# A change to a kernel

A Trainium2 kernel in raw Bass. Each change is traced through the code before it is run; then its result is given, and at the end why.

## The inputs

From the reference program:

~~~python
kernel_name = 'mk_sandwich_d1_jaxref_r4_d56d23'
~~~

The reference program's inputs, by name, type and shape:

~~~text
L0_attn_x: float32 [4, 1024, 512]
L0_attn_Wq: float32 [512, 512]
L0_attn_Wk: float32 [512, 128]
L0_attn_Wv: float32 [512, 128]
L0_attn_Wo: float32 [512, 512]
L0_ffn_gate_w: float32 [64, 512]
L0_ffn_gate_up_proj: float32 [64, 512, 384]
L0_ffn_down_proj: float32 [64, 192, 512]
L0_ffn_shared_gate_w: float32 [384, 512]
L0_ffn_shared_up_w: float32 [384, 512]
L0_ffn_shared_down_w: float32 [512, 384]
~~~

## The kernel

This version passes the check below. Parts that the changes do not touch are left out, as marked.

~~~python
import numpy as np
import concourse.bass as bass
from concourse import mybir
from contextlib import ExitStack
NB, S, D = 4, 1024, 512
H, KVH, HD = 32, 8, 16
REP = H // KVH
P = 128
TT = S // P
NT = NB * TT
DC = D // P
NROT = H + KVH
NQK = NROT * HD
NQKV = NQK + KVH * HD
E, TOPK, CAP = 64, 6, 128
I, SI = 192, 384
IH = I // 2
SIC = SI // P
ROW = D + E + 1
TOKCOL = D + E
T = NB * S
EPS = 1e-5
NEG = -3.0e38
SROWS = 3 * HD
BROWS = SROWS + 2
ROWT = 64
HALF = 512
QPH = HALF // P
ONE = 2.0 ** 15
LEAST = 2.0 ** -100
SCALE_BITS = float(256 << 23)
UNSCALE = HD ** -0.5 / 16.0
def score_units():
    first, second = [], []
    for half, out in ((0, first), (1, second)):
        for kh in range(half + 1):
            for q in range(QPH * half, QPH * (half + 1)):
                w = min(HALF, (q + 1) * P - HALF * kh)
                if 2 * w <= HALF:
                    out += [(half, q, kh, w, (parity, parity + 2)) for parity in range(2)]
                else:
                    out += [(half, q, kh, w, (h,)) for h in range(REP)]
    return first, second
FIRST, SECOND = score_units()
UNITS = FIRST + SECOND
NU = len(UNITS)
NU0 = len(FIRST)
PUNITS = [(qh, kt, max(0, kt * P - qh * HALF)) for qh in range(2) for kt in range(QPH * (qh + 1))]
NP = len(PUNITS)
HALF1 = QPH
DIAG = [kt * P >= qh * HALF for qh, kt, _ in PUNITS]
NDIAG = sum(DIAG)
SLOTS = 4
BANKS = (0, 1, 7)
LAST_Q = TT - 1
# ... lines 56 to 68 left out
def stream_items():
    items = [("u", 0, u) for q in range(LAST_Q - 1, TT) for u in range(NU) if UNITS[u][1] == q]
    for g in range(KVH):
        follow = [("u", g + 1, u) for u in range(NU)] if g + 1 < KVH else []
        if follow:
            follow.insert(NU0 + 10, ("t0", g + 1))
        follow.insert(min(4, len(follow)) if g else 0, ("t1", g))
        items += follow
    return items
STACK_BANK = [4 + j % 2 for j in range(3 * (TT - 1))] + [6] * 3
EARLIER = []
EARLY = early_plan()
STREAM = stream_items()
BANK_OF, BEFORE, RANK = {}, {}, {}
_last, _turn = {}, 0
for _step, _item in EARLY + [(TT + 1, item) for item in STREAM]:
    _bank = 7
    if _step >= TT:
        _bank = BANKS[_turn % 3]
        _turn += 1
    BANK_OF[_item] = _bank
    BEFORE[_item] = _last.get(_bank)
    _last[_bank] = _item
    if _item[0] == "u":
        RANK[_item] = len(RANK)
PER_BATCH = len(RANK)
def plan_attention():
    LAT, DRAIN, ROWS = 0.06, 0.17, 2.1
    FAR = 1e9
    pe, act, pool = [], [], []
    now = {"pe": 0.0, "act": 0.5, "dve": 3.0, "pool": 2.0}
# ... lines 100 to 107 left out
    stackq = [0, 1, 2]
    st, ex, pv, scored, red, mask = {}, {}, {}, {}, {}, {}
    most, moved, freed, copied, turned = {("t0", 0): 0.0}, {}, {}, {}, {}
    rows = {("t0", 0): 0.0}
# ... lines 112 to 114 left out
    def before(key):
        g, i = key[0], key[1]
        return (g, i - 1) if i else (g - 1, NP - 1)
    def act_choices():
        out = []
        for j, at in turned.items():
            if j not in stacked:
                out.append((max(now["act"], at + LAT), 0, ("stack", j)))
        if expq and expq[0] in st:
            g, i, p = expq[0]
            at = st[expq[0]] + LAT
            n = NP * g + i - SLOTS
            if n >= 0 and p == 0:
                at = max(at, pv.get((n // NP, n % NP), FAR) + LAT)
            out.append((max(now["act"], at), 3, ("exp",) + expq[0]))
        if rawq:
            last = (rawq[0][0], HALF1 - 1 if rawq[0][1] == 0 else NP - 1)
            if last in pv:
                out.append((max(now["act"], pv[last] + LAT), 2, ("raw",) + rawq[0]))
        for item, at in moved.items():
            if item not in freed:
                out.append((max(now["act"], at + LAT), 1, ("max", item)))
        return [c for c in out if c[0] < FAR]
    def pool_choices():
        out = []
        if maskq and maskq[0] + (1,) in ex:
            out.append((max(now["pool"], ex[maskq[0] + (1,)] + LAT), 0, ("mask",) + maskq[0]))
        if finq:
            g, half = finq[0]
            unit = ("u", g, NU0 - 1 if half == 0 else NU - 1)
            if unit in red:
                out.append((max(now["pool"], red[unit] + LAT), 1, ("fin",) + finq[0]))
        if vq and (vq[0] - 2, NP - 1) in pv:
            out.append((max(now["pool"], pv[vq[0] - 2, NP - 1] + LAT), 2, ("v", vq[0])))
        return out
    def follow():
        while True:
            if redq and redq[0] in scored:
                item = redq.pop(0)
                w, heads = UNITS[item[2]][3:]
                now["dve"] = red[item] = max(now["dve"], scored[item] + LAT) + 0.065 + len(heads) * w / 960
                if item[2] == NU - 1:
                    now["dve"] = red[item] = now["dve"] + 0.3
                continue
            choices = act_choices()
            if choices:
                at, _, what = min(choices)
                act.append(what)
                if what[0] == "exp":
                    expq.pop(0)
                    now["act"] = ex[what[1:]] = at + 0.172 + 2 * (HALF - PUNITS[what[2]][2]) / 1200
                elif what[0] == "raw":
                    rawq.pop(0)
                    now["act"] = copied[what[1:]] = at + 0.6
                elif what[0] == "stack":
                    now["act"] = stacked[what[1]] = at + 1.02
                else:
                    now["act"] = freed[what[1]] = at + 0.27
                    rows[what[1]] = now["act"] + ROWS
                continue
            choices = pool_choices()
            if choices:
                at, _, what = min(choices)
                pool.append(what)
                if what[0] == "mask":
                    maskq.pop(0)
                    now["pool"] = mask[what[1:]] = at + 0.64
                elif what[0] == "fin":
                    finq.pop(0)
                    now["pool"] = at + 0.9
# ... lines 185 to 190 left out
    def bank_free(item):
        occupant = held[BANK_OF[item]]
        if occupant is None:
            return 0.0
        return (red if occupant[0] == "u" else freed).get(occupant, FAR) + LAT
    def can_score(item):
        if UNITS[item[2]][1] < LAST_Q or item[1] > 0:
            return 0.0
        return stacked.get(2, FAR) + LAT
    while stq or pvq or ring or stackq:
        follow()
        choices = []
        if stackq:
            j = stackq[0]
            at = 2.0 if j == 0 else stacked.get(j - 1, FAR) + LAT
            choices.append((max(now["pe"], at), 0, "stack"))
        if ring:
            item = ring[0]
            at = max(now["pe"], bank_free(item))
            if item[0] == "u":
                at = max(at, can_score(item))
                choices.append((at, 2, "one"))
            else:
                choices.append((max(at, most.get(item, FAR) + LAT), 1, "max"))
        if stq:
            g, i, p = stq[0]
            at = now["pe"]
            if g or i:
                at = max(at, ex.get(before(stq[0]) + (p,), FAR) + LAT)
            if p == 0 and i in (0, HALF1):
                at = max(at, rows.get(("t1" if i else "t0", g), FAR) + LAT)
            choices.append((at, 3, "st"))
        if pvq:
            g, i = pvq[0]
            at = max(now["pe"], ex.get((g, i, 1), FAR) + LAT)
            if DIAG[i]:
                at = max(at, mask.get((g, i), FAR) + LAT)
            if i == 0:
                at = max(at, vcopy.get(g, FAR) + LAT)
                at = max(at, copied.get((g - 1, 1), FAR) + LAT if g else stacked.get(2, FAR) + LAT)
            if i == HALF1:
                at = max(at, copied.get((g, 0), FAR) + LAT)
            choices.append((at, 4, "pv"))
        at, _, what = min(choices)
        if what == "stack":
            j = stackq.pop(0)
            now["pe"] = at + 0.61
            turned[j] = now["pe"] + DRAIN
            pe.append(("stack", j))
        elif what == "st":
            key = stq.pop(0)
            now["pe"] = at + (HALF - PUNITS[key[1]][2]) / 2400 + 0.006
            st[key] = now["pe"] + DRAIN
            pe.append(("st",) + key)
        elif what == "pv":
            key = pvq.pop(0)
            now["pe"] = at + 0.18 + (HALF - PUNITS[key[1]][2]) / 600 + 0.01
            pv[key] = now["pe"] + DRAIN
            pe.append(("pv",) + key)
        else:
            items = tuple(ring.pop(0) for _ in range(1))
            if what == "max":
                now["pe"] = at + 0.06
                moved[items[0]] = now["pe"] + DRAIN
            else:
                half, q, kh, w, heads = UNITS[items[0][2]]
                now["pe"] = at + len(heads) * (w / 2400 + 0.004 + (0.086 if q // QPH == kh else 0))
            for item in items:
                scored[item] = now["pe"] + DRAIN
                held[BANK_OF[item]] = item
            pe.append(("ring", items))
    follow()
    return pe, act, pool
PE_ORDER, ACT_ORDER, POOL_ORDER = plan_attention()
def program(nc, x, w_qkv, w_o, gate_w, w_gu, w_dn, sh_gu, sh_dn, rope_c, rope_s, out, x1_d, acc_d, acc2_d, disp_d):
    f32, bf16, f16 = mybir.dt.float32, mybir.dt.bfloat16, mybir.dt.float16
    i32, u32 = mybir.dt.int32, mybir.dt.uint32
    ALU, AX, ACT = mybir.AluOpType, mybir.AxisListType.X, mybir.ActivationFunctionType
    ctx = ExitStack()
    with ctx:
        def sb(name, shape, dt, where=ctx):
            return where.enter_context(nc.sbuf_tensor(name, shape, dt))
        def sem(name):
            return ctx.enter_context(nc.semaphore(name))
        id_f = sb("id_f", [P, P], f32)
        minus_half = sb("minus_half", [P, TT], f32)
        id_h = sb("id_h", [P, P], f16)
        ps = ctx.enter_context(nc.psum_tensor("ps", [P, 8, 512], f32))
        psh = [ps[:, k, :].bitcast(f16) for k in range(8)]
        att = ExitStack()
        wqkv_sb = sb("wqkv_sb", [P, DC, NQKV], f32, att)
        wo_sb = sb("wo_sb", [P, DC, D], f32, att)
        gw_sb = sb("gw_sb", [P, DC, E], f32, att)
        shgu_sb = sb("shgu_sb", [P, DC, 2 * SI], f32, att)
        shdn_sb = sb("shdn_sb", [P, SIC, D], f32, att)
        ropec_sb = sb("ropec_sb", [P, TT, HD], f32, att)
        ropes_sb = sb("ropes_sb", [P, TT, HD], f32, att)
        sel = sb("sel", [P, 2, P], bf16, att)
        above = sb("above", [P, P + ROWT], bf16, att)
        wmax = sb("wmax", [P, 2], f32, att)
        wtop = sb("wtop", [2, 1], f32, att)
        wdiag = sb("wdiag", [2, 2], f32, att)
        wpow = sb("wpow", [P, 2], f32, att)
        wscale = sb("wscale", [P, 2], f32, att)
        unscale = sb("unscale", [P, 1], f32, att)
        stk_q = [sb(f"stk_q{k}", [P, H, 4, HD], f16, att) for k in range(2)]
        stk_k = [sb(f"stk_k{k}", [P, KVH, 2, 4, HD], f16, att) for k in range(2)]
        before = sb("before", [P, P], bf16, att)
        ones_b = sb("ones_b", [P, P], bf16, att)
        iota_e = sb("iota_e", [P, E], f32, att)
        blank = sb("blank", [P, ROW], f32, att)
        tok = sb("tok", [P, 1], f32, att)
        kT = sb("kT", [P, KVH, S], f16, att)
        v_all = sb("v_all", [P, TT, KVH, HD], f32, att)
        v_ones = [sb(f"v_ones{k}", [P, TT, 32], f32, att) for k in range(2)]
        raw = sb("raw", [P, KVH, S], f32, att)
        rmax = sb("rmax", [P, 48], f32, att)
        nm = sb("nm", [P, 16], f32, att)
        mb = [sb(f"mb{k}", [P, 32], f16, att) for k in range(2)]
        mT = [sb(f"mT{k}", [32, P], f16, att) for k in range(2)]
# ... lines 311 to 319 left out
        qa = ExitStack()
        qT = sb("qT", [P, 2, H // 2, HALF], f16, qa)
        wa = ExitStack()
        xT = [sb(f"xT{k}", [P, DC, P], f32, wa) for k in range(2)]
# ... lines 324 to 327 left out
        wa = ExitStack()
        pr = [sb(f"pr{k}", [P, REP, HALF], f32, wa) for k in range(SLOTS)]
        wa.close()
        qa.close()
# ... lines 332 to 362 left out
        last = ExitStack()
# ... lines 364 to 374 left out
        XT = NT // (E // 4)
        ex.close()
        fi = ExitStack()
        FT = 2
        FB = 6
# ... lines 380 to 402 left out
        sc_done, sc_reduced = sem("sc_done"), sem("sc_reduced")
# ... lines 404 to 432 left out
        ENGINES, PHASES = 5, 2
        def wait_apart(eng, s, value):
            eng.wait_ge(s, value)
            eng.sem_inc(waits_passed, 1)
        def end_phase(eng, b, phase):
            eng.drain().then_inc(phase_end, 1)
            wait_apart(eng, phase_end, (b * PHASES + phase + 1) * ENGINES)
        def end_late_phase(eng, k):
            eng.drain().then_inc(phase_end, 1)
            eng.wait_ge(phase_end, (NB * PHASES + k + 1) * ENGINES)
# ... lines 443 to 448 left out
        def _(sp):
# ... lines 450 to 454 left out
            def load_x(b, t):
                sp.dma_start(xin[t % 2][:], x_t[bass.ds(TT * b + t, 1)].squeeze(0)).then_inc(x_in[t % 2], 16)
            with sp.Fori(0, NB) as b:
# ... lines 458 to 460 left out
                def rows(g, half):
                    gg = KVH * b + g
                    sp.wait_ge(maxT_copied, 2 * gg + half + 1)
                    for part in range(2):
                        for parity in range(2):
                            row = ROWT * parity + SROWS + part
                            sp.dma_start(qT[row:row + 1, half, bass.ds(2 * g, 2), :],
                                         mT[half][16 * part + 8 * parity:16 * part + 8 * parity + 8, :]).then_inc(max_rows[half], 16)
                rows(0, 0)
                blank_rows = disp_d.rearrange("(g e p) c -> g p e c", g=KVH, p=P)
                def clear(g):
                    sp.dma_start(acc2_t[bass.ds(TT * b + g, 1)].squeeze(0), blank[:, 0:D]).then_inc(acc_blank, 16)
                    with sp.If(b < 1):
                        sp.dma_start(blank_rows[bass.ds(g, 1)].squeeze(0),
                                     blank[:].unsqueeze(1).broadcast_to((P, E // KVH, ROW))).then_inc(disp_blank, 16)
# ... lines 476 to 505 left out
            def load_weights(e, k):
                sp.dma_start(gu_sb[k][:], w_gu[bass.ds(e, 1)].squeeze(0)).then_inc(ew_in[k], 16)
                sp.dma_start(dn_sb[k][:], w_dn[bass.ds(e, 1)].squeeze(0)).then_inc(ew_in[k], 16)
            def load_rows(e, k):
                sp.dma_start(gx[k][:], disp_d[bass.ds(CAP * e, CAP)]).then_inc(gx_in[k], 16)
            def load_x1(i):
                sp.dma_start(x1_all[:, bass.ds(XT * i, XT), :],
                             x1_t[bass.ds(XT * i, XT)].rearrange("n p d -> p n d")).then_inc(x1_back, 16)
# ... lines 514 to 529 left out
            def load_f(j, k):
                sp.dma_start(fy[k][:], acc_f[j]).then_inc(f_in[k], 16)
                sp.dma_start(fz[k][:], acc2_f[j]).then_inc(f_in[k], 16)
# ... lines 533 to 543 left out
        def _(pe):
# ... lines 545 to 548 left out
            pe.matmul(ps[:, 7, 0:2], v_ones[0][0:2, 0:4, :].rearrange("p t c -> p (t c)"), wdiag[:],
                      start=True, stop=True).then_inc(wmax_spread, 1)
            pe.wait_ge(scale_ready, 1)
            XTB = 6
            def bank2(k):
                return ps[:, 2 * k:2 * k + 2, :].rearrange("p a n -> p (a n)")
            with pe.Fori(0, NB) as b:
                def x_transpose(t):
                    n = TT * b + t
                    pe.wait_ge(xn_ready, n + 1)
                    if t >= 1:
                        pe.wait_ge(xt_copied, n)
                    for c in range(DC):
                        last = pe.transpose(ps[:, XTB, c * P:(c + 1) * P], xn[t % 2][:, c * P:(c + 1) * P], id_f[:])
                    last.then_inc(xt_done, 1)
                def qkv_chunk(t, c):
                    n = TT * b + t
                    acc = bank2(t % 2)
                    if c == 0:
                        pe.wait_ge(xt_copied, n + 1)
                        if t >= 2:
                            pe.wait_ge(qkv_read, n - 1)
                    pe.matmul(acc[:, 0:512], xT[t % 2][:, c, :], wqkv_sb[:, c, 0:512], start=c == 0, stop=c == DC - 1)
                    last = pe.matmul(acc[:, 512:NQKV], xT[t % 2][:, c, :], wqkv_sb[:, c, 512:NQKV],
                                     start=c == 0, stop=c == DC - 1)
                    if c == DC - 1:
                        last.then_inc(qkv_done, 1)
                def stack_transpose(t, j):
# ... lines 577 to 579 left out
                    if t == TT - 1:
                        pe.wait_ge(stack_copied, 3 * n + j)
                    elif 3 * t + j >= 2:
                        pe.wait_ge(stack_copied, 3 * n + j - 1)
                    bank = psh[STACK_BANK[3 * t + j]]
                    for i in range(8):
                        if j < 2:
                            src = stk_q[t % 2][:, 16 * j + 2 * i:16 * j + 2 * i + 2, :, :].rearrange("p h k d -> p (h k d)")
                        else:
                            src = stk_k[t % 2][:, i, :, :, :].rearrange("p r k d -> p (r k d)")
                        last = pe.transpose(bank[:, i * P:(i + 1) * P], src, id_h[:])
                    last.then_inc(stack_done, 1)
                def free_bank(item):
                    held = BEFORE[item]
                    if held is None:
                        if BANK_OF[item] < 2:
                            pe.wait_ge(qkv_read, TT * b + TT - 1)
                    elif held[0] == "u":
                        pe.wait_ge(sc_reduced, PER_BATCH * b + RANK[held] + 1)
                    else:
                        pe.wait_ge(maxT_copied, 2 * (KVH * b + held[1]) + (held[0] == "t1") + 1)
                def score_units(items):
                    g = items[0][1]
                    for k in range(len(UNITS[items[0][2]][4])):
                        stage = []
                        for item in items:
                            half, q, kh, w, heads = UNITS[item[2]]
                            h = heads[k]
                            r = ROWT * (h % 2)
                            o = ps[:, BANK_OF[item], k * w:(k + 1) * w]
                            diag = q // QPH == kh
                            last = pe.matmul(o, qT[r:r + SROWS, half, 2 * g + h // 2, q % QPH * P:(q % QPH + 1) * P],
                                             kT[r:r + SROWS, g, kh * HALF:kh * HALF + w], start=True, stop=not diag)
                            if diag:
                                stage.append((o, r, w))
                            elif k == len(heads) - 1:
                                last.then_inc(sc_done, 1)
                        for o, r, w in stage:
                            pe.matmul(o[:, w - P:w], sel[r:r + ROWT, 0, :], above[r:r + ROWT, r:r + P],
                                      start=False, stop=False)
                        for o, r, w in stage:
                            last = pe.matmul(o[:, w - ROWT:w], sel[r:r + ROWT, 1, :], above[r:r + ROWT, r:r + ROWT],
                                             start=False, stop=True)
                            if k == len(heads) - 1:
                                last.then_inc(sc_done, 1)
                def max_transpose(item, bank):
                    half = int(item[0] == "t1")
                    pe.wait_ge(max_ready, 2 * (KVH * b + item[1]) + half + 1)
                    pe.transpose(psh[bank][0:32, 0:P], mb[half][:], id_h[:]).then_inc(maxT_done, 1)
                def ring(items):
                    for item in items:
                        free_bank(item)
                        if item[0] == "u" and item[1] == 0:
                            pe.wait_ge(stack_copied, 3 * (TT * b + UNITS[item[2]][1] + 1))
                    if items[0][0] == "u":
                        score_units(items)
                    else:
                        max_transpose(items[0], BANK_OF[items[0]])
                x_transpose(0)
                for s in range(TT + 1):
                    early = [item for step, item in EARLY if step == s]
                    for c in range(DC):
                        if s < TT:
                            qkv_chunk(s, c)
                        if s >= 2 and c < 3:
                            stack_transpose(s - 2, c)
# ... lines 646 to 651 left out
                def outputs(g, i):
# ... lines 653 to 664 left out
                    for h in range(REP):
                        last = pe.matmul(ps[32 * h:32 * h + 32, 6, c0:HALF], v_ones[g % 2][:, kt, :],
                                         pr[i % SLOTS][:, h, 0:HALF - c0], start=kt == 0,
                                         stop=kt == QPH * (qh + 1) - 1)
                    last.then_inc(pv_done, 1)
                def scores_transposed(g, i, pair):
# ... lines 671 to 676 left out
                    if i >= 1 or g >= 1:
                        pe.wait_ge(exp_done, 2 * NP * gg + 2 * i + pair - 1)
                    elif pair == 0:
                        pe.wait_ge(qkv_read, TT * (b + 1))
                    else:
                        pe.wait_ge(stack_copied, 3 * TT * (b + 1) - 3)
                    for h in range(2):
                        r = ROWT * h
                        last = pe.matmul(ps[:, 2 + 2 * pair + h, 0:HALF - c0],
                                         kT[r:r + BROWS, g, kt * P:(kt + 1) * P],
                                         qT[r:r + BROWS, qh, 2 * g + pair, c0:HALF],
                                         start=True, stop=True)
                    last.then_inc(st_done, 1)
                for what in PE_ORDER:
                    if what[0] == "stack":
                        stack_transpose(TT - 1, what[1])
                    elif what[0] == "st":
                        scores_transposed(*what[1:])
                    elif what[0] == "pv":
                        outputs(*what[1:])
                    else:
# ... lines 698 to 700 left out
                for s in range(TT + 3):
# ... lines 702 to 732 left out
                    if 0 <= t < TT:
                        pe.wait_ge(pick_ready, TT * b + t + 1)
                        pe.matmul(ps[:, 6, E:2 * E], before[:], pick[:], start=True, stop=False)
                        pe.matmul(ps[:, 6, E:2 * E], ones_b[:], taken[:], start=False, stop=True).then_inc(pos_done, 1)
                    t = s - 1
                    if 0 <= t < TT:
# ... lines 739 to 787 left out
            end_late_phase(pe, 0)
            def expert(i, k, skip_first=False, last_one=False):
                e = 4 * i + k
                gu = ps[:, 1 + k % 2, 0:2 * I]
                def half_gate_up(c0):
                    for c in range(c0, c0 + 2):
                        last = pe.matmul(gu, gxT[k % 2][:, c, :], gu_sb[k][:, c, :], start=c == 0, stop=c == DC - 1)
                    return last
# ... lines 796 to 810 left out
            def hidden_transpose(e, k2):
                pe.wait_ge(eh_ready, e + 1)
                for c in range(2):
                    last = pe.transpose(ps[0:IH, 3, c * P:(c + 1) * P], eh[k2][:, c * IH:(c + 1) * IH], id_f[:])
                last.then_inc(eht_done, 1)
            def down(e, k):
                pe.wait_ge(ehT_copied, e + 1)
                if not (isinstance(e, int) and e < 2):
                    pe.wait_ge(eo_ready, e - 1)
                for c in range(2):
                    last = pe.matmul(ps[:, 4 + k % 2, :], ehT[k % 2][:, c, :], dn_sb[k][:, c, :], start=c == 0, stop=c == 1)
                last.then_inc(edn_done, 1)
# ... lines 823 to 838 left out
        def _(act):
# ... lines 840 to 850 left out
            with act.Fori(0, NB) as b:
                def copy_xT(t):
                    act.wait_ge(xt_done, TT * b + t + 1)
                    act.activation(xT[t % 2][:].rearrange("p c j -> p (c j)"), ps[:, 6, :], ACT.Copy).then_inc(xt_copied, 1)
                def copy_stack(t, j):
                    n = TT * b + t
                    act.wait_ge(stack_done, 3 * n + j + 1)
                    src = psh[STACK_BANK[3 * t + j]].rearrange("p (h j) -> p h j", j=P)
                    dst = (qT[:, t // QPH, 8 * j:8 * j + 8, t % QPH * P:(t % QPH + 1) * P] if j < 2 else kT[:, :, t * P:(t + 1) * P])
                    act.activation(dst, src, ACT.Copy).then_inc(stack_copied, 1)
                def highs(t):
                    n = TT * b + t
                    k = t % 2
                    act.wait_ge(rot_ready, n + 1)
                    if t >= 2:
                        act.wait_ge(stack_done, 3 * (n - 1))
                    act.activation(stk_q[k][:, :, 0:3:2, :],
                                   rot[k][:, 0:H, :].unsqueeze(2).broadcast_to((P, H, 2, HD)), ACT.Copy)
                    act.activation(stk_k[k][:].rearrange("p g r k d -> p (g r) (k d)")[:, :, 0:2 * HD],
                                   rot[k][:, H:NROT, :].unsqueeze(2).broadcast_to((P, KVH, 4, HD)),
                                   ACT.Copy).then_inc(high_ready, 1)
                def copy_maxT(item):
                    half = int(item[0] == "t1")
                    act.wait_ge(maxT_done, 2 * (KVH * b + item[1]) + half + 1)
                    act.activation(mT[half][:], psh[BANK_OF[item]][0:32, 0:P], ACT.Copy).then_inc(maxT_copied, 1)
                copy_xT(0)
                for s in range(TT + 1):
# ... lines 878 to 899 left out
                def copy_outputs(g, half):
                    gg = KVH * b + g
                    act.wait_ge(pv_done, NP * gg + (HALF1 if half == 0 else NP))
                    act.activation(raw[:, g, half * HALF:(half + 1) * HALF],
                                   ps[:, 6, :], ACT.Copy).then_inc(pv_copied, 1)
                def exponentials(g, i, pair):
                    gg = KVH * b + g
                    c0 = PUNITS[i][2]
                    act.wait_ge(st_done, 2 * NP * gg + 2 * i + pair + 1)
                    if pair == 0 and NP * g + i >= SLOTS:
                        act.wait_ge(pv_done, NP * gg + i - SLOTS + 1)
                    act.activation(pr[i % SLOTS][:, 2 * pair:2 * pair + 2, 0:HALF - c0],
                                   ps[:, 2 + 2 * pair:4 + 2 * pair, 0:HALF - c0], ACT.Exp,
                                   scale=factor).then_inc(exp_done, 1)
# ... lines 914 to 961 left out
            def copy_rowsT(e, k):
                act.wait_ge(gxt_done, e + 1)
                act.activation(gxT[k % 2][:].rearrange("p c j -> p (c j)"), ps[:, 0, :], ACT.Copy).then_inc(gxT_copied, 1)
            def expert(e, k, skip_first=False, last_one=False):
                if not last_one:
                    copy_rowsT(e + 1, k + 1)
                if not skip_first:
                    hiddenT(e - 1, k - 1)
                act.wait_ge(egu_done, e + 1)
                if not skip_first:
                    act.wait_ge(eh_ready, e)
                act.activation(esg[:], ps[:, 1 + k % 2, 0:I], ACT.Silu).then_inc(esg_ready, 1)
            def hiddenT(e, k):
                act.wait_ge(eht_done, e + 1)
                act.activation(ehT[k % 2][:].rearrange("p c j -> p (c j)"), ps[0:IH, 3, 0:2 * P], ACT.Copy).then_inc(ehT_copied, 1)
# ... lines 977 to 988 left out
        def _(dve):
# ... lines 990 to 994 left out
            def stats(b, t):
                n = TT * b + t
                k = t % 2
                dve.wait_ge(x_in[k], 16 * ((TT // 2) * b + t // 2 + 1))
                dve.bn_stats(st6[:, k, :], xin[k][:])
                dve.drain()
                dve.bn_aggr(mv[:, k, :], st6[:, k, :])
                dve.drain()
                dve.tensor_scalar(vr[:, k:k + 1], mv[:, k, 1:2], EPS, None, ALU.add).then_inc(var_ready, 1)
            def normalise(b, t):
                n = TT * b + t
                k = t % 2
                dve.wait_ge(rstd_ready, n + 1)
                if t >= 2:
                    dve.wait_ge(xt_done, n - 1)
                dve.tensor_scalar(xn[k][:], xin[k][:], mv[:, k, 0:1], rstd[:, k:k + 1],
                                  ALU.subtract, ALU.mult).then_inc(xn_ready, 1)
# ... lines 1012 to 1016 left out
            for j, w in qk_w:
                last = dve.tensor_reduce(wmax[:, j:j + 1], w, mybir.AxisListType.XY, ALU.max, apply_absolute_value=True)
            last.then_inc(wmax_ready, 1)
            dve.wait_ge(wmaxT_done, 1)
            dve.tensor_reduce(wtop[:], ps[0:2, 7, 0:P], AX, ALU.max)
            dve.drain()
            dve.tensor_scalar(wdiag[:], id_f[0:2, 0:2], wtop[:], None, ALU.mult).then_inc(wtop_ready, 1)
            dve.wait_ge(wmax_spread, 1)
            dve.tensor_scalar(wpow[:], ps[:, 7, 0:2], LEAST, None, ALU.max)
            dve.drain()
            dve.tensor_scalar(wpow[:].bitcast(i32), wpow[:].bitcast(i32), 0x7F800000, None, ALU.bitwise_and)
            dve.drain()
            dve.tensor_scalar(wscale[:].bitcast(i32), wpow[:].bitcast(i32), -1.0, SCALE_BITS, ALU.mult, ALU.add)
            dve.scalar_tensor_tensor(unscale[:], wpow[:, 0:1], UNSCALE, wpow[:, 1:2], ALU.mult, ALU.mult)
            dve.drain()
# ... lines 1032 to 1034 left out
            with dve.Fori(0, NB) as b:
                def rotate(t):
                    n = TT * b + t
                    k = t % 2
                    dve.wait_ge(qkv_done, n + 1)
                    acc = ps[:, 2 * k:2 * k + 2, :].rearrange("p a n -> p (a n)")
                    qk = acc[:, 0:NQK].rearrange("p (h d) -> p h d", d=HD)
                    qk2 = acc[:, 0:NQK].rearrange("p (h d two) -> p h d two", d=HD // 2, two=2)
                    cos = ropec_sb[:, t, :].unsqueeze(1).broadcast_to((P, NROT, HD))
                    sn = ropes_sb[:, t, 0:HD // 2].unsqueeze(1).broadcast_to((P, NROT, HD // 2))
                    sp_ = ropes_sb[:, t, HD // 2:HD].unsqueeze(1).broadcast_to((P, NROT, HD // 2))
                    rb2 = rot_b[:].rearrange("p h (d two) -> p h d two", two=2)
                    dve.tensor_tensor(rot_a[:], qk, cos, ALU.mult)
                    dve.tensor_tensor(rb2[:, :, :, 0], qk2[:, :, :, 1], sn, ALU.mult)
                    dve.tensor_tensor(rb2[:, :, :, 1], qk2[:, :, :, 0], sp_, ALU.mult)
                    dve.tensor_copy(v_all[:, t, :, :], acc[:, NQK:NQKV].rearrange("p (h d) -> p h d", d=HD)).then_inc(qkv_read, 1)
                    dve.drain()
                    if t >= 2:
                        dve.wait_ge(low_ready, n - 1)
                        dve.wait_ge(stack_done, 3 * (n - 1))
                    dve.tensor_tensor(rot[k][:], rot_a[:], rot_b[:], ALU.add).then_inc(rot_ready, 1)
                def reduce_unit(item):
                    half, q, kh, w, heads = UNITS[item[2]]
                    dve.wait_ge(sc_done, PER_BATCH * b + RANK[item] + 1)
                    n = len(heads)
                    if item[1] and item[2] in (0, NU0):
                        dve.wait_ge(max_ready, 2 * (KVH * b + item[1]) - 1 + (item[2] == NU0))
                    base = 16 * (half + kh)
                    dst = rmax[:, base:base + 16].rearrange("p (r h q) -> p r h q", r=2, q=QPH)
                    dve.tensor_reduce(dst[:, heads[0] % 2, heads[0] // 2:heads[0] // 2 + n, q % QPH],
                                      ps[:, BANK_OF[item], 0:n * w].rearrange("p (h k) -> p h k", k=w),
                                      AX, ALU.max).then_inc(sc_reduced, 1)
                    if item[2] == NU - 1:
                        dve.drain()
                        dve.tensor_tensor(rmax[:, 16:32], rmax[:, 16:32], rmax[:, 32:48], ALU.max).then_inc(parts_joined, 1)
                for s in range(TT + 1):
                    if 1 <= s and s + 1 < TT:
                        normalise(b, s + 1)
                    if 1 <= s <= TT:
                        rotate(s - 1)
                    if s + 2 < TT:
                        stats(b, s + 2)
                    for step, item in EARLY:
                        if step == s and item[0] == "u":
                            reduce_unit(item)
                for item in STREAM:
                    if item[0] == "u":
                        reduce_unit(item)
                end_phase(dve, b, 0)
                def layer_stats(src, t, j, inc):
                    dve.bn_stats(cst6[:, j, :], src)
                    dve.drain()
                    dve.bn_aggr(cmv[:, j, :], cst6[:, j, :])
                    dve.drain()
                    dve.tensor_scalar(cvr[:, j:j + 1], cmv[:, j, 1:2], EPS, None, ALU.add).then_inc(inc, 1)
                for s in range(TT + 3):
                    t = s
# ... lines 1092 to 1102 left out
                    if 0 <= t < TT:
                        n = TT * b + t
                        dve.wait_ge(pos_done, n + 1)
                        dve.tensor_tensor(ohpos[:], onehot[:], ps[:, 6, E:2 * E].unsqueeze(1).broadcast_to((P, TOPK, E)), ALU.mult)
                        dve.tensor_tensor(taken[:], taken[:], pick[:], ALU.add)
                        dve.drain()
                        dve.tensor_reduce(posk[:], ohpos[:], AX, ALU.add)
                        dve.drain()
                        dve.tensor_scalar(over[:], posk[:], float(CAP), float(E * CAP), ALU.is_ge, ALU.mult)
                        dve.scalar_tensor_tensor(slotf[:], idxf[:], float(CAP), posk[:], ALU.mult, ALU.add)
                        dve.drain()
                        dve.tensor_tensor(slot_i[:, t % 4, :], slotf[:], over[:], ALU.add).then_inc(slot_ready, 1)
                    t = s - 1
                    if 0 <= t < TT:
# ... lines 1117 to 1125 left out
                    if 0 <= t < TT:
                        n = TT * b + t
                        dve.wait_ge(rt_done, n + 1)
                        if t >= 1:
                            dve.wait_ge(pexp_ready, n)
                        dve.tensor_reduce(nmax[:], ps[:, 6, 0:E], AX, ALU.max, negate=True).then_inc(nmax_ready, 1)
                    t = s - 1
                    if 0 <= t < TT:
# ... lines 1134 to 1137 left out
                    if 0 <= t < TT:
# ... lines 1139 to 1154 left out
                        with nc.allow_low_precision("a sum of zeros and at most one 1"):
                            dve.tensor_reduce(pick[:], onehot[:].rearrange("p k e -> p e k"), AX, ALU.add).then_inc(pick_ready, 1)
                    t = s - 1
                    if 0 <= t < TT:
# ... lines 1159 to 1163 left out
                        dve.tensor_scalar(x2[t % 4][:, 0:D], x1[t % 2][:], cmv[:, 1, 0:1], crs[:, 1:2],
                                          ALU.subtract, ALU.mult).then_inc(x2_ready, 1)
                        dve.tensor_scalar(tok[:], tok[:], float(P), None, ALU.add)
                    t = s - 2
                    if 0 <= t < TT:
# ... lines 1169 to 1181 left out
            def gated(e, k):
                dve.wait_ge(esg_ready, e + 1)
                gu = ps[:, 1 + k % 2, :]
                dve.tensor_tensor(eh[k % 2][:], gu[:, I:2 * I], esg[:], ALU.mult).then_inc(eh_ready, 1)
            def scaled_at(i, k, first=False):
                e = 4 * i + k
                dve.wait_ge(edn_done, e + 1)
                if not first:
                    dve.wait_ge(added[k % 2], 16 * (2 * i + k // 2 - 1))
                dve.tensor_copy(etok[k][:], gx[k][:, TOKCOL:TOKCOL + 1].bitcast(i32))
                dve.tensor_scalar(eo[k][:], ps[:, 4 + k % 2, :], gx[k][:, bass.ds(D + e, 1)], None,
                                  ALU.mult).then_inc(eo_ready, 1)
            gated(0, 0)
            for k in range(1, 4):
                gated(k, k)
                scaled_at(0, k - 1, first=True)
            gated(4, 0)
            scaled_at(0, 3, first=True)
            for k in range(1, 4):
                gated(4 + k, k)
# ... lines 1202 to 1212 left out
            def f_stats(j):
                k = j % 2
                fb = fy[j % FB]
                dve.wait_ge(f_in[j % FB], 32 * (j // FB + 1))
                dve.tensor_tensor(fb[:], fb[:], fz[j % FB][:], ALU.add)
                dve.drain()
                for f in range(FT):
                    dve.bn_stats(fst[:, k, f, :], fb[:, f, :])
                dve.drain()
                for f in range(FT):
                    dve.bn_aggr(fmv[:, k, f, :], fst[:, k, f, :])
                dve.drain()
                dve.tensor_scalar(fvr[:, k, :], fmv[:, k, :, 1], EPS, None, ALU.add).then_inc(fvar_ready, 1)
            f_stats(0)
            for j in range(fin):
                k = j % 2
                if j + 1 < fin:
                    f_stats(j + 1)
                dve.wait_ge(frs_ready, j + 1)
                for f in range(FT):
                    last = dve.tensor_scalar(fy[j % FB][:, f, :], fy[j % FB][:, f, :], fmv[:, k, f, 0:1], frs[:, k, f:f + 1],
                                             ALU.subtract, ALU.mult)
                last.then_inc(fn_ready, 1)
        @block.gpsimd
        def _(pool):
            for m in (id_h, id_f):
                pool.memset(m[:], 0.0)
            pool.memset(minus_half[:], -0.5)
            pool.memset(sel[:], 0.0)
            pool.memset(above[:], 0.0)
            pool.memset(before[:], 0.0)
            pool.memset(ones_b[:], 1.0)
            for k in range(2):
                pool.memset(v_ones[k][:], 1.0)
            pool.memset(blank[:], 0.0)
            pool.iota(tok[:], pattern=[[0, 1]], base=0, channel_multiplier=1, allow_small_or_imprecise_dtypes=True)
            pool.iota(iota_e[:], pattern=[[1, E]], base=0, channel_multiplier=0, allow_small_or_imprecise_dtypes=True)
            pool.drain()
            for m in (id_h, id_f):
                pool.affine_select(out=m[:], in_=m[:], compare_op=ALU.not_equal, fill=1.0, base=0,
                                   pattern=[[-1, P]], channel_multiplier=1)
            for k in range(2):
                part = sel[:, k, ROWT * k:ROWT * k + ROWT]
                for base in (0, -ROWT):
                    pool.affine_select(out=part, in_=part, compare_op=ALU.not_equal, fill=1.0, base=base,
                                       pattern=[[-1, ROWT]], channel_multiplier=1)
                    pool.drain()
            pool.affine_select(out=above[:], in_=above[:], compare_op=ALU.is_ge, fill=NEG, base=0,
                               pattern=[[-1, P + ROWT]], channel_multiplier=1)
            pool.affine_select(out=before[:], in_=before[:], compare_op=ALU.is_ge, fill=1.0, base=0,
                               pattern=[[-1, P]], channel_multiplier=1)
            pool.iota(blank[:, TOKCOL:TOKCOL + 1].bitcast(i32), pattern=[[0, 1]], base=T, channel_multiplier=1)
            pool.drain().then_inc(const_ready, 1)
            def power(b, t):
                n = TT * b + t
                k = t % 2
                pool.wait_ge(var_ready, n + 1)
                pool.tensor_tensor(rstd[:, k:k + 1], vr[:, k:k + 1], minus_half[:, 0:1], ALU.pow).then_inc(rstd_ready, 1)
            power(0, 0)
            power(0, 1)
            with pool.Fori(0, NB) as b:
                def lows(t):
                    n = TT * b + t
                    k = t % 2
                    pool.wait_ge(high_ready, n + 1)
                    pool.tensor_tensor(stk_q[k][:, :, 1, :], rot[k][:, 0:H, :], stk_q[k][:, :, 0, :], ALU.subtract)
                    pool.tensor_tensor(stk_k[k][:, :, :, 2, :], rot[k][:, H:NROT, :].unsqueeze(2).broadcast_to((P, KVH, 2, HD)),
                                       stk_k[k][:, :, :, 0, :], ALU.subtract).then_inc(low_ready, 1)
                def finish_half(g, half):
                    gg = KVH * b + g
                    if half == 0:
                        wait_apart(pool, sc_reduced, PER_BATCH * b + RANK["u", g, NU0 - 1] + 1)
                    else:
                        wait_apart(pool, parts_joined, gg + 1)
# ... lines 1287 to 1301 left out
                def copy_v(g):
                    pool.tensor_copy(v_ones[g % 2][:, :, 0:HD], v_all[:, :, g, :]).then_inc(v_ready, 1)
                def mask(g, i):
                    wait_apart(pool, exp_done, 2 * NP * (KVH * b + g) + 2 * i + 2)
                    tile = pr[i % SLOTS][:, :, 0:P]
                    pool.affine_select(out=tile, in_=tile, compare_op=ALU.is_ge, fill=0.0, base=0,
                                       pattern=[[0, REP], [1, P]], channel_multiplier=-1).then_inc(masked, 1)
                wait_apart(pool, qkv_read, TT * (b + 1))
                copy_v(0)
                copy_v(1)
                for what in POOL_ORDER:
                    if what[0] == "mask":
                        mask(*what[1:])
                    elif what[0] == "fin":
                        finish_half(*what[1:])
                    else:
# ... lines 1318 to 1321 left out
                for s in range(TT + 3):
                    t = s - 1
                    if 0 <= t < TT:
# ... lines 1325 to 1330 left out
                        if t >= 2:
                            pool.wait_ge(x1_out[k], 16 * (TT // 2 * b + t // 2 + 1))
                            pool.wait_ge(x2_ready, n - 1)
                        pool.tensor_tensor(x1[k][:], un[:], xres[k][:], ALU.add).then_inc(x1_ready, 1)
                        pool.wait_ge(cvar_ready, 2 * n + 2)
                        pool.tensor_tensor(crs[:, 1:2], cvr[:, 1:2], minus_half[:, 0:1], ALU.pow).then_inc(crs_ready, 1)
# ... lines 1337 to 1343 left out
                    if 0 <= t < TT:
                        n = TT * b + t
                        wait_apart(pool, slot_ready, n + 1)
                        for k in range(TOPK):
                            pool.indirect_dma_start(
                                out=disp_d, out_offset=bass.IndirectOffsetOnAxis(ap=slot_i[:, t % 4, k:k + 1], axis=0),
                                in_=x2[t % 4][:], in_offset=None, bounds_check=E * CAP - 1,
                                oob_is_err=False).then_inc(sent[t % 4], 16)
                    if s == TT + 1:
                        with pool.If(b < NB - 1):
# ... lines 1354 to 1360 left out
            def add_rows(e, k):
                wait_apart(pool, eo_ready, e + 1)
                pool.indirect_dma_start(
                    out=(acc_d, acc2_d)[k % 2], out_offset=bass.IndirectOffsetOnAxis(ap=etok[k][:], axis=0),
                    in_=eo[k][:], in_offset=None, bounds_check=T + CAP - 1, compute_op=ALU.add).then_inc(added[k % 2], 16)
            pool.wait_ge(acc_blank, 16 * (2 + NT))
            for k in range(4):
# ... lines 1368 to 1377 left out
            def f_sum(j):
                k = j % FB
                pool.wait_ge(fn_ready, j + 1)
                pool.tensor_tensor(fz[k][:], fy[k][:], x1_all[:, FT * j:FT * (j + 1), :], ALU.add).then_inc(fo_ready, 1)
            for j in range(T // (P * FT)):
                k = j % 2
# ... lines 1384 to 1388 left out
def rope_tables():
    half = HD // 2
    inv = (np.float32(1) / np.float32(10000) ** (np.arange(half, dtype=np.float32) / np.float32(half))).astype(np.float32)
    ang = np.outer(np.arange(S, dtype=np.float32), inv)
    c, s = np.cos(ang), np.sin(ang)
    return np.repeat(c, 2, axis=1).astype(np.float32), np.concatenate([-s, s], axis=1).astype(np.float32)
def kernel(**inputs):
# ... lines 1396 to 1413 left out
    args = [nc.dram_tensor(f"{k}_dram", v.shape, f32, kind="ExternalInput").ap() for k, v in arrays.items()]
    out = nc.dram_tensor("out_dram", (T, D), f32, kind="ExternalOutput").ap()
    x1_d = nc.dram_tensor("x1_scratch", (T, D), f32, kind="Internal").ap()
    acc_d = nc.dram_tensor("acc_scratch", (T + CAP, D), f32, kind="Internal").ap()
    acc2_d = nc.dram_tensor("acc2_scratch", (T + CAP, D), f32, kind="Internal").ap()
    disp_d = nc.dram_tensor("dispatch_scratch", (E * CAP, ROW), f32, kind="Internal").ap()
# ... lines 1420 to 1423 left out
~~~

## The check

Each version is built for the chip and then run in the instruction-level simulator with its race detector on. The run must end, and the outputs must be finite and agree with the reference within bounds. A version can fail by a data race, a semaphore race, a deadlock, NaN or inf, wrong values, a read of memory that it has not written, or a refusal by the build. The simulator fills memory that was never written with NaN and refuses most reads of bytes that still belong to an earlier tile.

## Change 1, to the kernel above

~~~diff
--- before.py
+++ after.py
@@ -152,7 +152,7 @@
             if redq and redq[0] in scored:
                 item = redq.pop(0)
                 w, heads = UNITS[item[2]][3:]
-                now["dve"] = red[item] = max(now["dve"], scored[item] + LAT) + 0.065 + len(heads) * w / 960
+                now["dve"] = red[item] = max(now["dve"], scored[item] + LAT) + 0.065 + len(heads) * w / 960 + (0.065 * (len(heads) - 1) if UNITS[item[2]][1] // QPH == UNITS[item[2]][2] else 0)
                 if item[2] == NU - 1:
                     now["dve"] = red[item] = now["dve"] + 0.3
                 continue
@@ -254,7 +254,7 @@
                 moved[items[0]] = now["pe"] + DRAIN
             else:
                 half, q, kh, w, heads = UNITS[items[0][2]]
-                now["pe"] = at + len(heads) * (w / 2400 + 0.004 + (0.086 if q // QPH == kh else 0))
+                now["pe"] = at + len(heads) * (w / 2400 + 0.004)
             for item in items:
                 scored[item] = now["pe"] + DRAIN
                 held[BANK_OF[item]] = item
@@ -285,8 +285,7 @@
         shdn_sb = sb("shdn_sb", [P, SIC, D], f32, att)
         ropec_sb = sb("ropec_sb", [P, TT, HD], f32, att)
         ropes_sb = sb("ropes_sb", [P, TT, HD], f32, att)
-        sel = sb("sel", [P, 2, P], bf16, att)
-        above = sb("above", [P, P + ROWT], bf16, att)
+        future = sb("future", [P, HALF], f32, att)
         wmax = sb("wmax", [P, 2], f32, att)
         wtop = sb("wtop", [2, 1], f32, att)
         wdiag = sb("wdiag", [2, 2], f32, att)
@@ -599,29 +598,14 @@
                     else:
                         pe.wait_ge(maxT_copied, 2 * (KVH * b + held[1]) + (held[0] == "t1") + 1)
                 def score_units(items):
-                    g = items[0][1]
-                    for k in range(len(UNITS[items[0][2]][4])):
-                        stage = []
-                        for item in items:
-                            half, q, kh, w, heads = UNITS[item[2]]
-                            h = heads[k]
+                    for item in items:
+                        half, q, kh, w, heads = UNITS[item[2]]
+                        for k, h in enumerate(heads):
                             r = ROWT * (h % 2)
-                            o = ps[:, BANK_OF[item], k * w:(k + 1) * w]
-                            diag = q // QPH == kh
-                            last = pe.matmul(o, qT[r:r + SROWS, half, 2 * g + h // 2, q % QPH * P:(q % QPH + 1) * P],
-                                             kT[r:r + SROWS, g, kh * HALF:kh * HALF + w], start=True, stop=not diag)
-                            if diag:
-                                stage.append((o, r, w))
-                            elif k == len(heads) - 1:
-                                last.then_inc(sc_done, 1)
-                        for o, r, w in stage:
-                            pe.matmul(o[:, w - P:w], sel[r:r + ROWT, 0, :], above[r:r + ROWT, r:r + P],
-                                      start=False, stop=False)
-                        for o, r, w in stage:
-                            last = pe.matmul(o[:, w - ROWT:w], sel[r:r + ROWT, 1, :], above[r:r + ROWT, r:r + ROWT],
-                                             start=False, stop=True)
-                            if k == len(heads) - 1:
-                                last.then_inc(sc_done, 1)
+                            last = pe.matmul(ps[:, BANK_OF[item], k * w:(k + 1) * w],
+                                             qT[r:r + SROWS, half, 2 * item[1] + h // 2, q % QPH * P:(q % QPH + 1) * P],
+                                             kT[r:r + SROWS, item[1], kh * HALF:kh * HALF + w], start=True, stop=True)
+                        last.then_inc(sc_done, 1)
                 def max_transpose(item, bank):
                     half = int(item[0] == "t1")
                     pe.wait_ge(max_ready, 2 * (KVH * b + item[1]) + half + 1)
@@ -1055,15 +1039,25 @@
                     dve.tensor_tensor(rot[k][:], rot_a[:], rot_b[:], ALU.add).then_inc(rot_ready, 1)
                 def reduce_unit(item):
                     half, q, kh, w, heads = UNITS[item[2]]
-                    dve.wait_ge(sc_done, PER_BATCH * b + RANK[item] + 1)
                     n = len(heads)
                     if item[1] and item[2] in (0, NU0):
                         dve.wait_ge(max_ready, 2 * (KVH * b + item[1]) - 1 + (item[2] == NU0))
+                    if q // QPH == kh:
+                        wait_apart(dve, sc_done, PER_BATCH * b + RANK[item] + 1)
+                    else:
+                        dve.wait_ge(sc_done, PER_BATCH * b + RANK[item] + 1)
                     base = 16 * (half + kh)
                     dst = rmax[:, base:base + 16].rearrange("p (r h q) -> p r h q", r=2, q=QPH)
-                    dve.tensor_reduce(dst[:, heads[0] % 2, heads[0] // 2:heads[0] // 2 + n, q % QPH],
-                                      ps[:, BANK_OF[item], 0:n * w].rearrange("p (h k) -> p h k", k=w),
-                                      AX, ALU.max).then_inc(sc_reduced, 1)
+                    if q // QPH == kh:
+                        for k, h in enumerate(heads):
+                            score = ps[:, BANK_OF[item], k * w:(k + 1) * w]
+                            last = dve.tensor_tensor_reduce(score, score, future[:, HALF - w:HALF], 1.0, NEG, ALU.add, ALU.max,
+                                                            dst[:, h % 2, h // 2:h // 2 + 1, q % QPH])
+                        last.then_inc(sc_reduced, 1)
+                    else:
+                        dve.tensor_reduce(dst[:, heads[0] % 2, heads[0] // 2:heads[0] // 2 + n, q % QPH],
+                                          ps[:, BANK_OF[item], 0:n * w].rearrange("p (h k) -> p h k", k=w),
+                                          AX, ALU.max).then_inc(sc_reduced, 1)
                     if item[2] == NU - 1:
                         dve.drain()
                         dve.tensor_tensor(rmax[:, 16:32], rmax[:, 16:32], rmax[:, 32:48], ALU.max).then_inc(parts_joined, 1)
@@ -1238,8 +1232,7 @@
             for m in (id_h, id_f):
                 pool.memset(m[:], 0.0)
             pool.memset(minus_half[:], -0.5)
-            pool.memset(sel[:], 0.0)
-            pool.memset(above[:], 0.0)
+            pool.memset(future[:], 0.0)
             pool.memset(before[:], 0.0)
             pool.memset(ones_b[:], 1.0)
             for k in range(2):
@@ -1251,14 +1244,8 @@
             for m in (id_h, id_f):
                 pool.affine_select(out=m[:], in_=m[:], compare_op=ALU.not_equal, fill=1.0, base=0,
                                    pattern=[[-1, P]], channel_multiplier=1)
-            for k in range(2):
-                part = sel[:, k, ROWT * k:ROWT * k + ROWT]
-                for base in (0, -ROWT):
-                    pool.affine_select(out=part, in_=part, compare_op=ALU.not_equal, fill=1.0, base=base,
-                                       pattern=[[-1, ROWT]], channel_multiplier=1)
-                    pool.drain()
-            pool.affine_select(out=above[:], in_=above[:], compare_op=ALU.is_ge, fill=NEG, base=0,
-                               pattern=[[-1, P + ROWT]], channel_multiplier=1)
+            pool.affine_select(out=future[:, HALF - P:HALF], in_=future[:, HALF - P:HALF], compare_op=ALU.is_ge, fill=NEG, base=0,
+                               pattern=[[-1, P]], channel_multiplier=1)
             pool.affine_select(out=before[:], in_=before[:], compare_op=ALU.is_ge, fill=1.0, base=0,
                                pattern=[[-1, P]], channel_multiplier=1)
             pool.iota(blank[:, TOKCOL:TOKCOL + 1].bitcast(i32), pattern=[[0, 1]], base=T, channel_multiplier=1)
~~~

### Trace

1. The diff, in order.
   - `follow`: the planned DVE time of two-head diagonal units grows.
   - Planner PE branch: the 0.086 mask cost is dropped.
   - Allocation: `sel` and `above` (bf16) go and `future` [P, 512] f32 comes.
   - `score_units`: one matmul per head into `BANK_OF[item]`, one `sc_done` increment per item.
   - `reduce_unit`: the `max_ready` wait moves ahead of the `sc_done` wait. Diagonal units use `wait_apart` and one `tensor_tensor_reduce` per head, writing PSUM and `rmax`.
   - GpSimd setup: memset and one `affine_select` on `future`; the `sel` loop with its drains goes.

2. Planner. Could new timings give an order that deadlocks? `STREAM`, `EARLY`, `BANK_OF`, `BEFORE` and `RANK` come from static lists, so semaphore targets do not move. `PE_ORDER`, `ACT_ORDER` and `POOL_ORDER` come from one walk in which each visible choice waits for its predecessors: `bank_free` for banks, `ex` for PSUM of the transposed scores, `pv` for `pr` slots, `rows` for the max rows. Changing a duration changes which ready choice goes first, while the printed dependencies are still respected. Parts of `follow` are left out, and the changed lines touch durations only.

3. Space. `future` takes 2048 bytes per partition; `sel` took 512 and `above` 192 * 2 = 384. Growth is 1152 bytes. Several allocations are left out, so a total cannot be formed. This remains a small uncertainty.

4. Who writes `future` before its first read? `pool.memset(future[:], 0.0)` precedes `pool.drain()`, then the select covers columns 384..511, and `pool.drain().then_inc(const_ready, 1)` closes the setup. The removed inner drains served only the two selects on one part of `sel`. For DVE, `dve.wait_ge(wmaxT_done, 1)` and `dve.wait_ge(wmax_spread, 1)` stand before the batch loop. The second follows a PE matmul reading `v_ones[0]`, which GpSimd sets in the same setup; the wait for `const_ready` on PE or DVE is in unprinted lines. DVE also reads `id_f`, finished by that same drain, before the loop. Those reads need the same ordering, so `future` rides on it.

5. Are the mask values aligned? The select keeps 0 where p - j >= 0 and fills -3.0e38 where j > p. For q = 0, w = 128 and the slice is `future[:, 384:512]`. For q = 1, w = 256: columns 256..511, zeros for the first 128 keys, triangle over the last. For q = 7, kh = 1, w = 1024 - 512 = 512: the whole buffer. For q = 6, w = 384, so the triangle covers keys 768..895 of rows 768..895. The diagonal block is always the last 128 columns, so the same keys are masked as before. Adding an ordinary finite score to -3.0e38 stays finite, and key j = 0 of the block is always allowed.

6. PE side. For unit (0, 1, 0, 256, (0, 2)), head 0 writes columns 0..255 and head 2 columns 256..511 of one bank. Each matmul is `start=True, stop=True`. The second clears written-bits of the bank but not data, and nothing accumulates later, so head 0's result stands. `last.then_inc(sc_done, 1)` is outside the head loop and inside the item loop: one increment per item, as `RANK[item] + 1` expects. Matmuls complete in program order by the Trainium skill, so the increment covers both heads. `free_bank` still runs in `ring` first.

7. DVE now writes PSUM. Is that ordered against the next occupant of the bank? `last.then_inc(sc_reduced, 1)` is on the final head's instruction, and PE waits `PER_BATCH * b + RANK[held] + 1` before reuse. The first head's instruction carries no increment; the skill calls the VectorE queue strict FIFO, with the next op held until the pipe empties, so the last completion covers the earlier one. `rotate` likewise lets one `qkv_read` stand for four reads of a bank. Before the write, `wait_apart(dve, sc_done, ...)` follows the matmul. ACT does not touch the bank until a max transpose passes through it, after `free_bank`.

8. Operand legality. The output is fp32 in PSUM, which VectorE may write. One tensor input is in PSUM and one in SBUF, so the limit of one PSUM tensor input holds, and the two-SBUF-input hang condition does not arise. Input and output are the same elements. `dst[:, h % 2, h // 2:h // 2 + 1, q % QPH]` is [P, 1] fp32 in `rmax`. The argument order 1.0, NEG, add, max, accumulator reads as scale, initial value, op0, op1, output; -3.0e38 is a neutral start for the maximum. The builder's signature is not printed.

9. Destination columns. For heads (1, 3) the old reduce wrote r = 1, h index 0..1; the new loop writes (1, 0) and (1, 1). For heads (2,) both write (0, 1). Bases are 0, 16 and 32 as before. Diagonal units per group are 12 + 12 and full ones 16: 40 = NU, all 48 columns written.

10. The moved wait. For g = 1, unit 0 in batch 0, DVE waits `max_ready >= 1`, then `sc_done`. Both had to pass before the reduce already, and neither producer depends on an action between the two DVE waits, so no cycle is added. Unit NU0 = 12 is (1, 4, 0), not diagonal, and needs `max_ready >= 2` for g = 1. The wait covers later units of the half, since STREAM runs them in order. `finish_half` is partly left out, but its printed waits use `sc_reduced` at unit 11 and `parts_joined`; unit 11 is diagonal and increments after its accumulator output.

11. `waits_passed`. DVE adds 24 * 8 * 4 = 768 increments. GpSimd already adds to it and `end_phase` on other engines does too; no printed line waits on it. The total stays comparable to `sc_done` at 40 * 8 * 4 = 1280.

12. Same-engine neighbours. Two consecutive reduces touch disjoint PSUM columns and disjoint `rmax` columns; neither reads the other's result. After unit NU - 1 (diagonal) `dve.drain()` precedes the join of `rmax[:, 16:32]` and `rmax[:, 32:48]`. A read-after-write without a drain does not appear.

13. Weighing. The riskiest new access is the DVE in-place write of score banks 0, 1 and 7; it is closed by `last.then_inc(sc_reduced, 1)` with the wait in `free_bank`. What remains is builder acceptance of the fused reduce and the 1152 bytes. No printed line shows a failure, so a pass is the forecast.

Verdict before the run: it passes the check (chance of passing: 80 in 100).

### Result

The version passed the check. It also gave the right result on a Trainium2 chip.

## Why change 1 passed

A near version failed with a data race:

~~~text
RaceCondition: Single-core race (core 0)
WRITE(junk) without proper synchronization with prior op WRITE(junk) which is DVE instruction #54, but this WRITE is only synchronized with DVE instructions through #52.
Prior Instruction I-6683 : DVE TENSOR_TENSOR_REDUCE_ADD_MAX out=[dt.float32@junk_set:[[512, 128], [1, 128]], dt.float32@rmax_set:[[48, 128], [4, 1]]] in=[dt.float32@ps_set+3584:[[4096, 128], [1, 128]], dt.float32@future_set+384:[[512, 128], [1, 128]], -300000000000000000000000000000000000000, 1] isa_opcode=174 verify=True op_name=TENSOR_TENSOR_REDUCE_ADD_MAX rd1_en=True subdim=0 shape=CustomDveShape.TTSS imm2=0.0 row=1 perf_max=0 stateful=False 
[cut]
~~~

From that version to this one:

~~~diff
--- before.py
+++ after.py
@@ -153,5 +153,5 @@
                 item = redq.pop(0)
                 w, heads = UNITS[item[2]][3:]
-                now["dve"] = red[item] = max(now["dve"], scored[item] + LAT) + 0.065 + len(heads) * w / 960
+                now["dve"] = red[item] = max(now["dve"], scored[item] + LAT) + 0.065 + len(heads) * w / 960 + (0.065 * (len(heads) - 1) if UNITS[item[2]][1] // QPH == UNITS[item[2]][2] else 0)
                 if item[2] == NU - 1:
                     now["dve"] = red[item] = now["dve"] + 0.3
@@ -255,5 +255,5 @@
             else:
                 half, q, kh, w, heads = UNITS[items[0][2]]
-                now["pe"] = at + len(heads) * (w / 2400 + 0.004 + (0.086 if q // QPH == kh else 0))
+                now["pe"] = at + len(heads) * (w / 2400 + 0.004)
             for item in items:
                 scored[item] = now["pe"] + DRAIN
@@ -287,5 +287,4 @@
         ropes_sb = sb("ropes_sb", [P, TT, HD], f32, att)
         future = sb("future", [P, HALF], f32, att)
-        junk = sb("junk", [P, HALF], f32, att)
         wmax = sb("wmax", [P, 2], f32, att)
         wtop = sb("wtop", [2, 1], f32, att)
@@ -1052,6 +1051,6 @@
                     if q // QPH == kh:
                         for k, h in enumerate(heads):
-                            last = dve.tensor_tensor_reduce(junk[:, 0:w], ps[:, BANK_OF[item], k * w:(k + 1) * w],
-                                                            future[:, HALF - w:HALF], 1.0, NEG, ALU.add, ALU.max,
+                            score = ps[:, BANK_OF[item], k * w:(k + 1) * w]
+                            last = dve.tensor_tensor_reduce(score, score, future[:, HALF - w:HALF], 1.0, NEG, ALU.add, ALU.max,
                                                             dst[:, h % 2, h // 2:h // 2 + 1, q % QPH])
                         last.then_inc(sc_reduced, 1)
~~~

The easiest place to break was the full-size output that `tensor_tensor_reduce` must write besides its maximum. The near version sent every such output to one buffer, `junk[:, 0:w]`. Its message reports a `WRITE(junk)` against a prior `WRITE(junk)`, DVE instruction #54, with ordering known only through #52. The prior instruction reads `ps_set+3584`, which is bank 7, and writes 128 columns of `junk`. The later writer is not named; it is likely the next masked reduce. Two DVE instructions wrote the same bytes with no drain or completed wait between them.

The passing version drops `junk` and writes each result over its own input: `score = ps[:, BANK_OF[item], k * w:(k + 1) * w]`. Heads of one unit take disjoint columns. Units in different banks are disjoint. A unit that reuses a bank is ordered through semaphores: `last.then_inc(sc_reduced, 1)`, then PE's `pe.wait_ge(sc_reduced, PER_BATCH * b + RANK[held] + 1)` in `free_bank`, then new matmuls, then `wait_apart(dve, sc_done, ...)`. So the next DVE write over those columns follows a semaphore that the earlier unit's last reduce raised.

The rule comes from the message: the checker wants explicit ordering between DVE writes to the same bytes. The two planner hunks in that diff alter time estimates. These may reorder the PE, ACT and GpSimd lists, but not the DVE reduces, which follow `EARLY` and `STREAM`.

The trace in hindsight. The forecast was right. Step 7 decided it, with step 12: bank reuse goes through `sc_reduced`, and the heads of one unit touch disjoint columns. Step 12 claimed disjoint PSUM columns for any two consecutive reduces, which is too wide: the bank loop gives every early item of a step below `TT` bank 7, and each unit starts at column 0, so successive early units there overlap and, within a step, are ordered only by the `sc_reduced` and `sc_done` chain. The checker's message shows that queue order alone does not satisfy it for overlapping DVE writes, and disjoint columns carry the two heads' writes within a unit. Step 7 overstated the Trainium skill, whose VectorE page adds that a next op that is not held starts earlier and that the pipeline flush is not a data-visibility fence.

Recounted: 1152 bytes of growth, 24 diagonal units per group, 768 `waits_passed` increments per run and 1280 `sc_done` increments agree with the code. Step 11's total rests on lines left out.

The pass settles the doubts on space, on the `tensor_tensor_reduce` argument order, on the unprinted `const_ready` wait behind step 4, and on the partly left-out planner of step 2. The chip run also gave the right result.

To carry over. When a fused reduce replaces a plain one, check where its full-size output goes: successive DVE writes to the same bytes of one scratch buffer need a drain or semaphore between them, while writing over the instruction's own input can reuse the ordering that already guards that buffer.
